# Transformer block with windowed attention, squared-ReLU MLP and spike counting

A Trainium2 kernel in raw Bass for eight cores, and a series of changes to it. Each change is traced through the code, then its result is given.

The kernel normalises 16 tiles of 128 tokens, turns them on the tensor engine, and forms gene and value projections that are kept in the large buffer `R1`. A loop over `NB` steps then runs scores, exponentials, masking, weighted sums, the output projection, the residual `x2`, a second normalisation and the first columns of the MLP as one software pipeline over tensor, scalar and vector engines. `second_matrix` applies the second MLP matrix, and `spikes` turns each result into a spike count by comparing it with five thresholds and adds the residual. All SBUF tensors lie at hand-chosen, often shared offsets, and PSUM is addressed by bank. Each engine runs its own program in order, and only counting semaphores order one engine's accesses against another's.

## The inputs

The reference program's inputs, by name, type and shape, before any split over the cores:

~~~text
L0_attn_x: float32 [8, 2048, 1024]
L0_attn_Wg: float32 [1024, 1024]
L0_attn_bg: float32 [1024]
L0_attn_Wv: float32 [1024, 1024]
L0_attn_bv: float32 [1024]
L0_attn_Wo: float32 [1024, 1024]
L0_attn_bo: float32 [1024]
L0_ffn_W_fc: float32 [4096, 1024]
L0_ffn_W_proj: float32 [1024, 4096]
~~~

## The kernel

This version passes the check below. Parts that the changes do not touch are left out, as marked.

~~~python
import contextlib
import numpy as np
import ml_dtypes
import concourse.bass as bass
import concourse.mybir as mybir
F32 = mybir.dt.float32
BF16 = mybir.dt.bfloat16
AF = mybir.ActivationFunctionType
ALU = mybir.AluOpType
AX = mybir.AxisListType.X
T, D, H, HD, FF = 2048, 1024, 16, 64, 4096
NT = T // 128
NC = D // 128
NF = FF // 128
BLK = 12288
NX = 7
ND = 32
BETA, THRESHOLD, NUM_STEPS = 0.9, 1.0, 5
CONST_VALS = [0.0, 1.0, 1e-8, 1e-5]
def spike_count(y):
    one, beta = np.float32(THRESHOLD), np.float32(BETA)
    mem, n = np.float32(0.0), 0
    for _ in range(NUM_STEPS):
        reset = np.float32(1.0) if mem - one > 0 else np.float32(0.0)
        mem = np.float32(np.float32(np.float32(beta * mem) + y) - reset * one)
        n += 1 if mem - one > 0 else 0
    return n
def spike_thresholds():
    found = []
    for k in range(1, NUM_STEPS + 1):
        lo, hi = 0, int(np.float32(4.0).view(np.int32))
        while hi - lo > 1:
            mid = (lo + hi) // 2
            if spike_count(np.int32(mid).view(np.float32)) >= k:
                hi = mid
            else:
                lo = mid
        found.append(float(np.int32(lo).view(np.float32)))
    return found
def build_core():
    nc = bass.Bass("TRN2", target_bir_lowering=False)
    xin = nc.dram_tensor("xin", [T, D], F32, kind="ExternalInput")
    wgT = nc.dram_tensor("wgT", [D, D], F32, kind="ExternalInput")
    wvT = nc.dram_tensor("wvT", [D, D], F32, kind="ExternalInput")
    woT = nc.dram_tensor("woT", [D, D], F32, kind="ExternalInput")
    wfcT = nc.dram_tensor("wfcT", [D, FF], F32, kind="ExternalInput")
    wprojT = nc.dram_tensor("wprojT", [FF, D], F32, kind="ExternalInput")
    bgo = nc.dram_tensor("bgo", [2, D], F32, kind="ExternalInput")
    bvp = nc.dram_tensor("bvp", [128, NC], F32, kind="ExternalInput")
    identb = nc.dram_tensor("identb", [128, 128], BF16, kind="ExternalInput")
    onesf = nc.dram_tensor("onesf", [128, 128], F32, kind="ExternalInput")
    onesb = nc.dram_tensor("onesb", [128, 64], BF16, kind="ExternalInput")
    w64 = nc.dram_tensor("w64", [128, 128], BF16, kind="ExternalInput")
    band = nc.dram_tensor("band", [128, 1024], BF16, kind="ExternalInput")
    constsI = nc.dram_tensor("constsI", [128, 4], F32, kind="ExternalInput")
    out = nc.dram_tensor("out", [T, D], F32, kind="ExternalOutput")
    x2d = nc.dram_tensor("x2d", [T, D], F32)
    xtd = nc.dram_tensor("xtd", [NT, 128, D], BF16)
    es = contextlib.ExitStack()
    def sem(name):
        return es.enter_context(nc.semaphore("sem_" + name))
    KB = 1024
    base = (nc.sbuf_base + 63) // 64 * 64
    def at(name, off, n, dt):
        return nc.alloc_sbuf_tensor_at(name, [128, n], dt, offset=base + off)
# ... lines 66 to 87 left out
    o = 5760
    bvrep = at("bvrep", o, 1024, BF16)
    bgB = at("bgB", o + 2 * KB, 1024, F32)
    cvec = at("cvec", o + 6 * KB, 1024, F32)
    xnTc = [at(f"xnT{i}", o + 6 * KB + 2 * KB * (i - 2), 1024, BF16) for i in range(2, 4)]
    cvh = at("cvh", o, 1024, BF16)
    frb = [at(f"frb{i}", o + 2 * KB * (i + 1), 512, F32) for i in range(3)]
    o += 10 * KB
    wo_sb = at("wo_sb", o, 8192, BF16)
    wpC = at("wpC", o, 8192, BF16)
    o += 16 * KB
    wg_sb = at("wg_sb", o, 8192, BF16)
    wv_sb = at("wv_sb", o + 16 * KB, 8192, BF16)
    wfcA = at("wfcA", o, 4 * 4096, BF16)
    o += 32 * KB
    R1 = at("R1", o, 4 * BLK, BF16)
    wfcB = at("wfcB", o, 4 * 4096, BF16)
    bo_sb = at("bo_sb", o + 2 * (3 * BLK + 8192 + 2048), 1024, F32)
    xe = [at(f"xe{i}", o + 2 * 3 * BLK + 4 * KB * i, 1024, F32) for i in range(4)]
    wpA = at("wpA", o + 32 * KB, 8 * 1024, BF16)
    wpB = at("wpB", o + 48 * KB, 12 * 1024, BF16)
    hA = at("hA", o + 72 * KB, 24 * 512, BF16)
    o += 96 * KB
    w = o
    xa = [at(f"xa{i}", w + 4 * KB * i, 1024, F32) for i in range(2)]
    w += 8 * KB
# ... lines 114 to 132 left out
    wpD = at("wpD", w, 4 * 1024, BF16)
    w += 8 * KB
    xr = [at(f"xr{i}", w + 4 * KB * i, 1024, F32) for i in range(2)]
    xT2b = at("xT2b", w, 4096, BF16)
    w += 8 * KB
    x2 = [at(f"x2{i}", w + 4 * KB * i, 1024, F32) for i in range(2)]
    x2r = [at(f"x2r{i}", w + 4 * KB * i, 1024, F32) for i in range(2)]
    w += 8 * KB
    rec = at("rec", w + 2 * KB, 512, F32)
    x2n = at("x2n", w + 4 * KB, 1024, BF16)
    xt2 = [at(f"xt2{i}", w + 6 * KB * i, 1024, BF16) for i in range(2)]
    ob = [at(f"ob{i}", w + 2 * KB * i, 512, F32) for i in range(3)]
    cnt = [at(f"cnt{i}", w + 6 * KB + KB * i, 512, BF16) for i in range(2)]
# ... lines 146 to 149 left out
    psT = [esb.enter_context(nc.psum_tensor(f"psT{i}", [128, 1024], BF16)) for i in range(2)]
    esb.close()
    ps = es.enter_context(nc.psum_tensor("ps", [128, 4096], F32))
    def bank(k, n=1):
        return ps[:, 512 * k:512 * (k + n)]
    SB = [6, 2]
    FB = [6, 7, 2, 3]
    YB = [4, 0]
# ... lines 158 to 176 left out
    s_Vh, s_vh = sem("Vh"), sem("vh")
    s_is, s_sm, s_scl, s_cm, s_cv = sem("is"), sem("sm"), sem("scl"), sem("cm"), sem("cv")
    s_S, s_e, s_m = sem("S"), sem("e"), sem("m")
    s_den, s_PV, s_ln, s_rec, s_pv = sem("den"), sem("PV"), sem("ln"), sem("rec"), sem("pv")
    s_xr = [sem("xr0"), sem("xr1")]
    s_O, s_x2, s_ch = sem("O"), sem("x2"), sem("ch")
    s_x2st = [sem("x2st0"), sem("x2st1")]
    s_mv2, s_bn2, s_lv2, s_rs2, s_x2n = (sem("mv2"), sem("bn2"), sem("lv2"), sem("rs2"),
                                         sem("x2n"))
    s_t2, s_xt2 = sem("t2"), sem("xt2")
    s_xst = [sem("xst0"), sem("xst1")]
    s_xT2 = {b: sem(f"xT2{b}") for b in range(1, 4)}
    s_F, s_r, s_h = sem("F"), sem("r"), sem("h")
# ... lines 190 to 194 left out
    CST = [(onesb_sb, onesb), (bvp_sb, bvp), (w64_sb, w64)]
    N_CST = 16 * (1 + len(CST))
    TH = spike_thresholds()
    def gT(t, c, r0, n=1):
        a = BLK * (t // 4) + 512 * c + 128 * (t % 4)
        return R1[r0:r0 + 64, a:a + 128 * n]
    def g2T(t, c, r0, n=1):
        a = BLK * (t // 4) + 4096 + 512 * c + 128 * (t % 4)
        return R1[r0:r0 + 64, a:a + 128 * n]
    def turned(t, second):
        a = BLK * (t // 4) + (4096 if second else 0)
        return R1[:, a:a + 4096].rearrange("p (c q) -> p c q", c=NC)[
            :, :, 128 * (t % 4):128 * (t % 4) + 128]
    def vtile(t):
        a = BLK * (t // 4) + 8192 + 1024 * (t % 4)
        return R1[:, a:a + 1024]
    def by_head(tensor, off, row):
        return bass.AP(tensor, off, [[row, 128], [1, H], [0, HD]])
    def heads(ap):
        return ap.rearrange("p (h d) -> p h d", h=H)
    def wfc(k, f):
        src, kk = (wfcA, k) if k < 4 else (wfcB, k - 4)
        return src[:, 4096 * kk + 128 * f:4096 * kk + 128 * f + 128]
    def wproj(f, nh):
        for src, f0, f1 in ((wpA, 0, 8), (wpB, 8, 20), (wpC, 20, 28), (wpD, 28, 32)):
            if f0 <= f < f1:
                return src[:, 1024 * (f - f0) + 512 * nh:1024 * (f - f0) + 512 * nh + 512]
    def hid(f):
        return hA[:, 512 * f:512 * f + 512] if f < 24 else hB[:, 512 * (f - 24):512 * (f - 23)]
    def scores(u):
        ap = bank(SB[u % 2], 2).rearrange("p (a k) -> p a k", a=2)
        return ap[:, :, 128:512] if u < 8 else ap
    def shares(tensor, u):
        ap = tensor[:].rearrange("p (a k) -> p a k", a=2)
        return ap[:, :, 128:512] if u < 8 else ap
    def x_tile(t):
        return xe[t - 2] if 2 <= t < 6 else xa[t % 2]
    def wait_x(engine, t):
        if 2 <= t < 6:
            engine.wait_ge(s_xe[t - 2], 16)
        else:
            engine.wait_ge(s_x[t % 2], 16 * (t // 2 + 1 if t < 2 else t // 2 - 1))
    def gene_bank(t, nh):
        return (1, 4)[nh] if t == 1 else 2 + nh
    def gene_count(t, nh):
        return {(0, 0): 1, (1, 0): 2, (0, 1): 3}.get((t, nh), 2 * t + nh + 1)
    V_ORDER = [(v, 0) for v in range(4)] + [(v, 1) for v in range(4)] + \
        [(v, nh) for v in range(4, NT - 3) for nh in range(2)]
    V_BEHIND = [0, 0, 0, 2, 3, 2, 1, 2, 2, 1, 2, 2, 1, 2, 2, 2]
    V_UNTIL = [sum(V_BEHIND[:t + 1]) for t in range(NT)]
    def values_at(t):
        return range(V_UNTIL[t] - V_BEHIND[t], V_UNTIL[t])
    def v_done(v):
        return V_ORDER.index((v, 1)) + 1
    def value_bank(i):
        return 4 + i % 2
    def wait_turned(engine, t, second):
        if second:
            engine.wait_ge(s_tg2[t % 2], 16 * (t // 2 + 1))
        else:
            engine.wait_ge(s_tg[t % 3], 16 * (t // 3 + 1))
    NB = 2 * (NT - 1) + 9 + 1
    def o_chunk(d):
        return d - 5 if 0 <= d - 5 < 2 * NT else None
    def x2_chunk(d):
        return d - 6 if 0 <= d - 6 < 2 * NT else None
    def at_step(d, first):
        return (d - first) // 2 if d >= first and (d - first) % 2 == 0 and \
            (d - first) // 2 < NT else None
    def early_f(d):
        return [2 * (d - ND), 2 * (d - ND) + 1] if d >= ND else []
    N_EARLY = 2 * (NB - ND)
    def sync_program(sp):
        sp.dma_start(out=xa[0][:], in_=xin[0:128, :]).then_inc(s_x[0], 16)
        sp.dma_start(out=con_sb[:], in_=constsI[:]).then_inc(s_con, 16)
        sp.dma_start(out=ident_sb[:], in_=identb[:]).then_inc(s_id, 16)
        sp.dma_start(out=bgB[0:1, :], in_=bgo[0:1, :]).then_inc(s_bg, 16)
        sp.dma_start(out=onesf_sb[:], in_=onesf[:]).then_inc(s_bg, 16)
        sp.dma_start(out=xa[1][:], in_=xin[128:256, :]).then_inc(s_x[1], 16)
# ... lines 274 to 278 left out
        def load_x(t):
            sp.wait_ge(s_xn, t - 1)
            sp.dma_start(out=x_tile(t)[:], in_=xin[128 * t:128 * (t + 1), :]
                         ).then_inc(s_xe[t - 2] if t < 6 else s_x[t % 2], 16)
        load_x(4)
        for t in range(2, NT + 2):
# ... lines 285 to 288 left out
            if t == 6:
                sp.dma_start(out=band_sb[:, 256:1024], in_=band[:, 256:1024]).then_inc(s_cst, 16)
                for dst, src in CST:
                    sp.dma_start(out=dst[:], in_=src[:]).then_inc(s_cst, 16)
            if t == 8:
                sp.dma_start(out=bo_sb[:], in_=bass.AP(bgo, D, [[0, 128], [1, D]])
                             ).then_inc(s_bo, 16)
            if 2 <= t <= NT + 1:
                q = t - 2
                sp.wait_ge(s_gh, q + 1)
                sp.dma_start_transpose(out=turned(q, False), in_=ghat[q % 3][:]
                                       ).then_inc(s_tg[q % 3], 16)
            if t >= 3:
                q = t - 3
                sp.wait_ge(s_g2, q + 1)
                sp.dma_start_transpose(out=turned(q, True), in_=gh2[q % 2][:]
                                       ).then_inc(s_tg2[q % 2], 16)
        sp.wait_ge(s_g2, NT)
        sp.dma_start_transpose(out=turned(NT - 1, True), in_=gh2[(NT - 1) % 2][:]
                               ).then_inc(s_tg2[(NT - 1) % 2], 16)
        def load_xr(tt):
            if tt >= 2:
                sp.wait_ge(s_x2, 2 * tt - 2)
            sp.dma_start(out=xr[tt % 2][:], in_=xin[128 * tt:128 * (tt + 1), :]
                         ).then_inc(s_xr[tt % 2], 16)
        def load_xT2(b):
            for i in range(2):
                sp.wait_ge(s_xst[i], 16 * 2 * b)
            if b >= 2:
                sp.wait_ge(s_F, NF * (b - 1))
            sp.dma_start(out=xT2[b % 2][:].rearrange("p (t k) -> p t k", t=4),
                         in_=xtd[4 * b:4 * b + 4, :, :].rearrange("t p k -> p t k")
                         ).then_inc(s_xT2[b], 16)
        def load_x2r(tt):
            if tt >= 2:
                sp.wait_ge(s_o, 2 * tt - 2)
            sp.wait_ge(s_x2st[tt % 2], 16 * (tt // 2 + 1))
            sp.dma_start(out=x2r[tt % 2][:], in_=x2d[128 * tt:128 * (tt + 1), :]
                         ).then_inc(s_x2r[tt % 2], 16)
        def store_xt(tt):
            sp.wait_ge(s_xt2, tt + 1)
            sp.dma_start(out=xtd[tt, :, :], in_=xt2[tt % 2][:]).then_inc(s_xst[tt % 2], 16)
        sp.wait_ge(s_V, 2 * NT - 4)
        sp.wait_ge(s_inv, NT)
        for t in range(NT - 3, NT):
            wait_turned(sp, t, False)
        for t in range(NT - 2, NT):
            wait_turned(sp, t, True)
        load_xr(0)
        load_xr(1)
        for tt in range(NT):
            sp.wait_ge(s_x2, 2 * tt + 2)
            if tt + 2 < NT:
                load_xr(tt + 2)
            sp.dma_start(out=x2d[128 * tt:128 * (tt + 1), :], in_=x2[tt % 2][:]
                         ).then_inc(s_x2st[tt % 2], 16)
            if tt - 1 >= 4:
                store_xt(tt - 1)
        store_xt(NT - 1)
        load_xT2(1)
        sp.wait_ge(s_x2n, NT)
        for i in range(2):
            sp.wait_ge(s_x2st[i], 16 * NT // 2)
        load_x2r(0)
        load_x2r(1)
        for tt in range(NT):
            if tt % 4 == 0 and tt // 4 + 2 < 4:
                load_xT2(tt // 4 + 2)
            for nh in range(2):
                n = 2 * tt + nh
                sp.wait_ge(s_o, n + 1)
                sp.dma_start(out=out[128 * tt:128 * (tt + 1), 512 * nh:512 * nh + 512],
                             in_=ob[n % 3][:]).then_inc(s_out[n % 3], 16)
            if tt + 2 < NT:
                load_x2r(tt + 2)
        for i in range(3):
            sp.wait_ge(s_out[i], 16 * len(range(i, 2 * NT, 3)))
    def gpsimd_program(gp):
        def load_cols(dst, src, nh, s):
            gp.dma_start(out=dst[:].rearrange("p (c d) -> p c d", c=NC)[:, :, 512 * nh:512 * nh + 512],
                         in_=src[:].rearrange("(c p) d -> p c d", p=128)[:, :, 512 * nh:512 * nh + 512]
                         ).then_inc(s, 16)
        for nh in range(2):
            load_cols(wg_sb, wgT, nh, s_wg[nh])
        gp.wait_ge(s_wg[1], 16)
        load_cols(wv_sb, wvT, 0, s_wv[0])
        gp.wait_ge(s_bd, 16)
        wait_x(gp, 3)
        wait_x(gp, 4)
        load_cols(wv_sb, wvT, 1, s_wv[1])
        def load_wfc(k):
            dst = wfcA[:, 4096 * k:4096 * (k + 1)] if k < 4 else wfcB[:, 4096 * (k - 4):4096 * (k - 3)]
            gp.dma_start(out=dst, in_=wfcT[128 * k:128 * (k + 1), :]).then_inc(s_wfc, 16)
        for t in range(NT):
            if t == NT - 1:
                gp.wait_ge(s_G, 2 * NT)
                load_wfc(0)
                load_wfc(1)
            if 5 <= t < 13:
                c = t - 5
                gp.dma_start(out=wo_sb[:, 1024 * c:1024 * c + 1024],
                             in_=woT[128 * c:128 * c + 128, :]).then_inc(s_wo, 16)
            gp.wait_ge(s_inv, t + 1)
            gp.wait_ge(s_gh, min(t + 2, NT))
            if t >= 2:
                wait_turned(gp, t - 2, True)
            gp.tensor_tensor(heads(gh2[t % 2][:]), heads(ghat[t % 3][:]),
                             by_head(inv_sb, H * t, 256), ALU.mult).then_inc(s_g2, 1)
        gp.wait_ge(s_PV, 4)
        gp.wait_ge(s_Vh, 4)
        load_wfc(2)
        gp.wait_ge(s_PV, 8)
        load_wfc(3)
        gp.wait_ge(s_PV, 12)
        load_wfc(4)
        gp.wait_ge(s_PV, 15)
        load_wfc(5)
        gp.wait_ge(s_PV, 18)
        load_wfc(6)
        gp.wait_ge(s_PV, 21)
        load_wfc(7)
        def load_wproj(dst, f0, f1, s):
            gp.dma_start(out=dst[:].rearrange("p (j d) -> p j d", d=1024),
                         in_=wprojT[128 * f0:128 * f1, :].rearrange("(j p) d -> p j d", p=128)
                         ).then_inc(s, 16)
        gp.wait_ge(s_PV, 28)
        load_wproj(wpA, 0, 8, s_wp[0])
        load_wproj(wpB, 8, 20, s_wp[1])
        gp.wait_ge(s_O, 2 * NT)
        load_wproj(wpC, 20, 28, s_wp[2])
        load_wproj(wpD, 28, 32, s_wp[3])
    def tensor_program(te):
        def turn(dst, src):
            for c in range(NC):
                mm = te.transpose(dst[:, 128 * c:128 * c + 128], src[:, 128 * c:128 * c + 128],
                                  ident_sb[:])
            return mm
        def turn_x(t):
            te.wait_ge(s_xn, t + 1)
            if t > 0:
                te.wait_ge(s_xT, t)
            turn(psT[0], xn[t % 2]).then_inc(s_trx, 1)
        def value_half(v, nh, at_bank):
            for k in range(NC):
                mm = te.matmul(bank(at_bank), xnT[v % NX][:, 128 * k:128 * k + 128],
                               wv_sb[:, 1024 * k + 512 * nh:1024 * k + 512 * nh + 512],
                               start=(k == 0), stop=(k == NC - 1))
            return mm
        def values(i):
            v, nh = V_ORDER[i]
            if v == 0:
                te.wait_ge(s_wv[nh], 16)
            if i == 0:
                te.wait_ge(s_g, 4)
            if i >= 2:
                te.wait_ge(s_vev, i - 1)
            value_half(v, nh, value_bank(i)).then_inc(s_V, 1)
        def last_values(v, nh):
            if v == NT - 3 and nh == 0:
                te.wait_ge(s_cv, 2)
            elif v == NT - 2:
                te.wait_ge(s_vev, 2 * NT - 5 + nh)
            elif v == NT - 1:
                te.wait_ge(s_vh, nh + 1)
            value_half(v, nh, nh).then_inc(s_Vh if v >= NT - 2 else s_V, 1)
        def genes(t, nh):
            if nh == 0:
                te.wait_ge(s_xT, t + 1)
            if t == 0:
                te.wait_ge(s_wg[nh], 16)
            elif (t, nh) == (1, 1):
                te.wait_ge(s_bb, 1)
            elif t == 2:
                te.wait_ge(s_g, (1, 3)[nh])
            elif t > 2:
                te.wait_ge(s_g, 2 * t - 1 + nh)
            for k in range(NC):
                mm = te.matmul(bank(gene_bank(t, nh)), xnT[t % NX][:, 128 * k:128 * k + 128],
                               wg_sb[:, 1024 * k + 512 * nh:1024 * k + 512 * nh + 512],
                               start=(k == 0), stop=(k == NC - 1))
            mm.then_inc(s_G, 1)
        def window(q):
            te.wait_ge(s_gh, q + 1)
            if q == 0:
                te.wait_ge(s_bs, 1)
            for nh in range(2):
                if q > 0:
                    te.wait_ge(s_pw, 2 * q - 1 + nh)
                    te.matmul(bank(6 + nh), bandm[:, 0:128],
                              ghat[(q - 1) % 3][:, 512 * nh:512 * nh + 512],
                              start=True, stop=False)
                te.matmul(bank(6 + nh), bandm[:, 128:256],
                          ghat[q % 3][:, 512 * nh:512 * nh + 512],
                          start=(q == 0), stop=True).then_inc(s_W, 1)
        te.wait_ge(s_id, 16)
        turn_x(0)
        te.wait_ge(s_bg, 32)
        for nh in range(2):
            mm = te.matmul(bank(4 + nh), onesf_sb[0:1, :], bgB[0:1, 512 * nh:512 * nh + 512],
                           start=True, stop=True)
        mm.then_inc(s_bm, 1)
        def constant_row(nh):
            if nh == 0:
                te.wait_ge(s_xT, NT)
                te.wait_ge(s_bvr, 1)
                te.wait_ge(s_wo, 16 * NC)
            for c in range(NC):
                mm = te.matmul(bank(nh), bvrep[:, 128 * c:128 * c + 128],
                               wo_sb[:, 1024 * c + 512 * nh:1024 * c + 512 * nh + 512],
                               start=(c == 0), stop=(c == NC - 1))
            mm.then_inc(s_cm, 1)
        genes(0, 0)
        turn_x(1)
        genes(1, 0)
        genes(0, 1)
        turn_x(2)
        genes(1, 1)
        genes(2, 0)
        genes(2, 1)
        turn_x(3)
        window(0)
        genes(3, 0)
        genes(3, 1)
        values(0)
        window(1)
        turn_x(4)
        values(1)
        genes(4, 0)
        genes(4, 1)
        window(2)
        values(2)
# ... lines 520 to 572 left out
        def weigh(d, what, dst, s):
            for k in range(2):
# ... lines 575 to 578 left out
                def lhs(t, a):
                    if what == "ones":
                        return onesb_sb[:]
                    return vtile(t)[:, 128 * p + 64 * a:128 * p + 64 * a + 64]
# ... lines 583 to 591 left out
                for a in range(2):
                    mm = te.matmul(dst[64 * a:64 * a + 64, c0 + 128:c0 + 256], lhs(qa + 1, a),
                                   e[:, 512 * a + 384:512 * a + 512], start=False, stop=True,
                                   tile_position=(0, 64 * a))
            mm.then_inc(s, 1)
        def first_matrix(F):
            b, f = F // NF, F % NF
            if F == 0:
                te.wait_ge(s_wfc, 16 * NC)
            if f == 0:
                if b == 0:
                    te.wait_ge(s_xt2, 4)
                else:
                    te.wait_ge(s_xT2[b], 16)
            if F >= 4:
                te.wait_ge(s_r, F - 3)
            elif F == 0:
                te.wait_ge(s_e, 2 * ND)
            for k in range(NC):
                if b == 0:
# ... lines 612 to 614 left out
                mm = te.matmul(bank(FB[F % 4]), wfc(k, f), rhs, start=(k == 0),
                               stop=(k == NC - 1))
            mm.then_inc(s_F, 1)
        def second_matrix(b):
            for tti in range(4):
                tt = 4 * b + tti
                y0 = YB[tt % 2]
                if tt == 0:
                    te.wait_ge(s_pv, ND)
                    te.wait_ge(s_ln, ND)
                if tt == 1:
                    te.wait_ge(s_x2, 2 * NT)
                    te.wait_ge(s_xt2, NT)
                if tt >= 2:
                    te.wait_ge(s_y, 2 * tt - 2)
                order = [(f, nh) for f in range(NF) for nh in range(2)]
                if tt == NT - 1:
                    order = [(f, nh) for nh in range(2) for f in range(NF)]
                for f, nh in order:
                    if tti == 0 and nh == 0:
                        te.wait_ge(s_h, NF * b + f + 1)
                    if tt == 0 and nh == 0 and f in (0, 8, 20, 28):
                        te.wait_ge(s_wp[(0, 8, 20, 28).index(f)], 16)
                    mm = te.matmul(bank(y0 + nh), hid(f)[:, 128 * tti:128 * tti + 128],
                                   wproj(f, nh), start=(f == 0), stop=(f == NF - 1))
                    if f == NF - 1:
                        mm.then_inc(s_pj, 1)
        score(0)
        score(1)
        last_values(NT - 3, 1)
        for d in range(NB):
            oc = o_chunk(d)
            if oc is not None:
# ... lines 648 to 655 left out
                if nh == 1 and tt >= 2:
                    te.wait_ge(s_xt2, tt - 1)
                te.matmul(bank(nh), w64_sb[:], cvh[:, 512 * nh:512 * nh + 512], start=True,
                          stop=False)
                for c in range(NC):
                    mm = te.matmul(bank(nh),
                                   pvT[g % 2][:, 256 * c + 128 * (tt % 2):256 * c + 128 * (tt % 2) + 128],
                                   wo_sb[:, 1024 * c + 512 * nh:1024 * c + 512 * nh + 512],
                                   start=False, stop=(c == NC - 1))
                mm.then_inc(s_O, 1)
            if d < ND and 2 * d + 2 < 2 * ND:
                score(2 * d + 2)
            tt = at_step(d, 9)
            if tt is not None:
                te.wait_ge(s_x2n, tt + 1)
                te.wait_ge(s_x2, min(2 * NT, 2 * tt + 4))
                turn(psT[1], x2n).then_inc(s_t2, 1)
            if d < ND:
                if 2 * d + 3 < 2 * ND:
# ... lines 675 to 695 left out
    def vector_program(ve):
        def stats(t):
            src = x_tile(t)
            wait_x(ve, t)
            if t >= 2:
                ve.wait_ge(s_mv, t - 1)
            for i in range(2):
                ve.bn_stats(st6[t % 2][:, 6 * i:6 * i + 6], src[:, 512 * i:512 * i + 512]
                            ).then_inc(s_bn, 1)
            ve.wait_ge(s_bn, 2 * t + 2)
            ve.bn_aggr(mv[:, 2 * (t % 4):2 * (t % 4) + 2], st6[t % 2][:]).then_inc(s_mv, 1)
        def shift(t):
            m = mv[:, 2 * (t % 4):2 * (t % 4) + 1]
            ve.wait_ge(s_rs, t + 1)
            ve.scalar_tensor_tensor(m, m, -1.0, rstd[:, t % 4:t % 4 + 1], ALU.mult, ALU.mult
                                    ).then_inc(s_nm, 1)
# ... lines 712 to 715 left out
        def added(t, nh):
            ve.wait_ge(s_G, gene_count(t, nh))
            if t >= 2:
                ve.wait_ge(s_sq, t - 1)
                ve.wait_ge(s_gh, t - 1)
            ve.tensor_tensor(g_sb[t % 2][:, 512 * nh:512 * nh + 512], bank(gene_bank(t, nh)),
                             bgB[:, 512 * nh:512 * nh + 512], ALU.add).then_inc(s_g, 1)
        def lengths(t):
            ve.wait_ge(s_sq, t + 1)
            ve.tensor_reduce(ssq[:, 16 * (t % 2):16 * (t % 2) + 16], heads(gsq[:]), AX, ALU.add
                             ).then_inc(s_ssq, 1)
        def unit_genes(t):
            ve.wait_ge(s_rq, t + 1)
            if t >= 3:
                ve.wait_ge(s_W, 2 * (t - 1))
                ve.wait_ge(s_g2, t - 2)
                wait_turned(ve, t - 3, False)
            ve.tensor_tensor(heads(ghat[t % 3][:]), heads(g_sb[t % 2][:]),
                             by_head(rq, 16 * (t % 2), 32), ALU.mult).then_inc(s_gh, 1)
        def products(q):
            for nh in range(2):
                ve.wait_ge(s_W, 2 * q + nh + 1)
                ve.wait_ge(s_ge, q)
                ve.tensor_tensor(prod[:, 512 * nh:512 * nh + 512], bank(6 + nh),
                                 ghat[q % 3][:, 512 * nh:512 * nh + 512], ALU.mult
                                 ).then_inc(s_pw, 1)
        def summed(q):
            ve.wait_ge(s_pw, 2 * q + 2)
            if q >= 2:
                ve.wait_ge(s_inv, q - 1)
            ve.tensor_reduce(gene[:, 16 * (q % 2):16 * (q % 2) + 16], heads(prod[:]), AX, ALU.add
                             ).then_inc(s_ge, 1)
# ... lines 748 to 818 left out
        for a in range(2):
            ve.tensor_scalar(scale2[64 * a:64 * a + 64, :],
                             irec[64 * a:64 * a + 64, :].rearrange("p (c a) -> p a c", a=2)[:, a, :],
                             0.5, None, ALU.mult).then_inc(s_sm, 1)
        ve.wait_ge(s_sm, 4)
        def scaled(u):
            g, p = u // 8, u % 8
            if g % 2 == 0 and u < 2 * ND:
                if p == 0:
                    for t in range(2 * g, 2 * g + 4):
                        wait_turned(ve, t, False)
                a = BLK * (g // 2) + 512 * p
                ve.tensor_scalar(R1[:, a:a + 512], R1[:, a:a + 512], scale2[:, p:p + 1], None,
                                 ALU.mult).then_inc(s_scl, 1)
        for u in range(4):
            scaled(u)
        def masked(u):
            ve.wait_ge(s_e, u + 1)
            e = shares(e_sb[u % 4], u)
            ve.tensor_tensor(e, e, shares(band_sb, u), ALU.mult).then_inc(s_m, 1)
        def squared(F):
            b, f = F // NF, F % NF
            ve.wait_ge(s_r, F + 1)
            if f == 0 and b > 0:
                ve.wait_ge(s_pj, 8 * b)
            ve.tensor_tensor(hid(f), frb[F % 3][:], frb[F % 3][:], ALU.mult).then_inc(s_h, 1)
        for d in range(NB):
            if d < ND:
# ... lines 847 to 849 left out
                scaled(2 * d + 5)
            oc = x2_chunk(d)
            if oc is not None:
                tt, nh = oc // 2, oc % 2
                ve.wait_ge(s_O, oc + 1)
                ve.wait_ge(s_xr[tt % 2], 16 * (tt // 2 + 1))
                if tt >= 2:
                    ve.wait_ge(s_x2st[tt % 2], 16 * (tt // 2))
                ve.tensor_tensor(x2[tt % 2][:, 512 * nh:512 * nh + 512], bank(nh),
                                 xr[tt % 2][:, 512 * nh:512 * nh + 512], ALU.add).then_inc(s_x2, 1)
            if 0 < d <= ND:
                q = d - 1
                g = q // 4
                if q == 0:
                    ve.wait_ge(s_V, 2 * NT - 4)
                elif q == 4:
                    ve.wait_ge(s_Vh, 4)
# ... lines 867 to 870 left out
                ve.tensor_tensor(pvT[g % 2][:, 512 * (q % 4):512 * (q % 4) + 512], bank(4), rec[:],
                                 ALU.mult).then_inc(s_pv, 1)
            if 1 <= d <= 4:
                n = d - 1
                ve.wait_ge(s_Vh, n + 1)
                ve.wait_ge(s_cv, 2)
                ve.tensor_copy(vtile(NT - 2 + n // 2)[:, 512 * (n % 2):512 * (n % 2) + 512],
                               bank(n % 2)).then_inc(s_vh, 1)
            if d == 2:
                ve.tensor_copy(cvh[:], cvec[:]).then_inc(s_ch, 1)
# ... lines 881 to 885 left out
            if tt is not None:
                ve.wait_ge(s_x2, 2 * tt + 2)
                if tt >= 2:
                    ve.wait_ge(s_mv2, tt - 1)
                else:
                    ve.wait_ge(s_mv, NT)
                for i in range(2):
                    ve.bn_stats(st6[tt % 2][:, 6 * i:6 * i + 6], x2[tt % 2][:, 512 * i:512 * i + 512]
                                ).then_inc(s_bn2, 1)
                ve.wait_ge(s_bn2, 2 * tt + 2)
                ve.bn_aggr(mv[:, 2 * (tt % 4):2 * (tt % 4) + 2], st6[tt % 2][:]).then_inc(s_mv2, 1)
            tt = at_step(d, 8)
            if tt is not None:
                ve.wait_ge(s_rs2, tt + 1)
                if tt > 0:
                    ve.wait_ge(s_t2, tt)
                ve.tensor_scalar(x2n[:], x2[tt % 2][:], mv[:, 2 * (tt % 4):2 * (tt % 4) + 1],
                                 rstd[:, tt % 4:tt % 4 + 1], ALU.subtract, ALU.mult
                                 ).then_inc(s_x2n, 1)
            for f in early_f(d):
                squared(f)
        def spikes(tt, nh):
            n = 2 * tt + nh
            y = bank(YB[tt % 2] + nh)
            ve.wait_ge(s_pj, n + 1)
            ve.tensor_scalar(cnt[n % 2][:], y, TH[0], None, ALU.is_gt).then_inc(s_c, 1)
            for k in range(1, NUM_STEPS):
                ve.wait_ge(s_c, 4 * n + k)
                if k == 1 and n > 0:
                    ve.wait_ge(s_o, n)
                op = ve.scalar_tensor_tensor(cnt[(n + k) % 2][:], y, TH[k], cnt[(n + k - 1) % 2][:],
                                             ALU.is_gt, ALU.add)
                op.then_inc(s_c if k < NUM_STEPS - 1 else s_y, 1)
            ve.wait_ge(s_y, n + 1)
            ve.wait_ge(s_x2r[tt % 2], 16 * (tt // 2 + 1))
            if n >= 3:
                ve.wait_ge(s_out[n % 3], 16 * (n // 3))
            ve.scalar_tensor_tensor(ob[n % 3][:], cnt[(n + NUM_STEPS - 1) % 2][:], 1.0 / NUM_STEPS,
                                    x2r[tt % 2][:, 512 * nh:512 * nh + 512], ALU.mult, ALU.add
                                    ).then_inc(s_o, 1)
        for b in range(4):
            for f in range(NF):
                if b > 0 or f >= N_EARLY:
                    squared(NF * b + f)
            if b == 0:
                for i in range(2):
                    ve.wait_ge(s_xst[i], 16 * 6)
                ve.wait_ge(s_t2, NT)
            for tti in range(4):
                for nh in range(2):
                    spikes(4 * b + tti, nh)
    def scalar_program(sc):
        sc.wait_ge(s_con, 16)
        def rstd_of(t, s_in, s_mid, s_done):
            sc.wait_ge(s_in, t + 1)
            sc.activation(lnv[:, t % 4:t % 4 + 1], mv[:, 2 * (t % 4) + 1:2 * (t % 4) + 2], AF.Ln,
                          bias=1e-5).then_inc(s_mid, 1)
            sc.wait_ge(s_mid, t + 1)
            sc.activation(rstd[:, t % 4:t % 4 + 1], lnv[:, t % 4:t % 4 + 1], AF.Exp, scale=-0.5
                          ).then_inc(s_done, 1)
        def out_x(t):
            sc.wait_ge(s_trx, t + 1)
            if t >= NX:
                sc.wait_ge(s_V, v_done(t - NX))
            sc.activation(xnT[t % NX][:], psT[0][:], AF.Identity).then_inc(s_xT, 1)
        def out_v(i):
            v, nh = V_ORDER[i]
            sc.wait_ge(s_V, i + 1)
            sc.activation(vtile(v)[:, 512 * nh:512 * nh + 512], bank(value_bank(i)),
                          AF.Identity).then_inc(s_vev, 1)
        def normed(t):
            sc.wait_ge(s_nm, t + 1)
            if t >= 2:
                sc.wait_ge(s_trx, t - 1)
            sc.activation(xn[t % 2][:], x_tile(t)[:], AF.Identity,
                          bias=mv[:, 2 * (t % 4):2 * (t % 4) + 1], scale=rstd[:, t % 4:t % 4 + 1]
                          ).then_inc(s_xn, 1)
# ... lines 963 to 965 left out
        sc.wait_ge(s_bm, 1)
        sc.activation(bgB[:], bank(4, 2), AF.Identity).then_inc(s_bb, 1)
        rstd_of(1, s_mv, s_lv, s_rs)
        normed(1)
        def unit(t):
            sc.wait_ge(s_ssq, t + 1)
            sc.activation(lnq[:], ssq[:, 16 * (t % 2):16 * (t % 2) + 16], AF.Ln, bias=1e-8
                          ).then_inc(s_lq, 1)
            sc.wait_ge(s_lq, t + 1)
            sc.activation(rq[:, 16 * (t % 2):16 * (t % 2) + 16], lnq[:], AF.Exp, scale=-0.5
                          ).then_inc(s_rq, 1)
        def inverse(q):
            ln = lni[:, 16 * (q % 2):16 * (q % 2) + 16]
            sc.wait_ge(s_ge, q + 1)
            sc.activation(ln, gene[:, 16 * (q % 2):16 * (q % 2) + 16], AF.Ln, bias=1.0
                          ).then_inc(s_li, 1)
            sc.wait_ge(s_li, q + 1)
            sc.activation(inv_sb[:, H * q:H * (q + 1)], ln, AF.Exp, scale=-1.0
                          ).then_inc(s_inv, 1)
        def squares(t):
            sc.wait_ge(s_g, 4 if t == 1 else 2 * t + 2 if t else 3)
            if t > 0:
                sc.wait_ge(s_ssq, t)
            sc.activation(gsq[:], g_sb[t % 2][:], AF.Square).then_inc(s_sq, 1)
        out_x(1)
        rstd_of(2, s_mv, s_lv, s_rs)
# ... lines 992 to 1014 left out
        out_x(5)
        unit(3)
        squares(4)
        inverse(2)
        rstd_of(6, s_mv, s_lv, s_rs)
        out_v(4)
        normed(6)
        unit(4)
        inverse(3)
        for t in range(5, NT):
            if t + 2 < NT:
                rstd_of(t + 2, s_mv, s_lv, s_rs)
            if t + 1 < NT:
                out_x(t + 1)
            squares(t)
            if t + 2 < NT:
                normed(t + 2)
            unit(t)
            inverse(t - 1)
# ... lines 1034 to 1038 left out
        def last_v(nh):
            sc.wait_ge(s_V, 2 * (NT - 3) + nh + 1)
            sc.activation(vtile(NT - 3)[:, 512 * nh:512 * nh + 512], bank(nh), AF.Identity
                          ).then_inc(s_vev, 1)
        def exps(u):
            sc.wait_ge(s_S, u + 1)
            if u == 0:
                sc.wait_ge(s_xn, NT)
            if u >= 4:
                sc.wait_ge(s_PV, u // 2 - 1)
            sc.activation(shares(e_sb[u % 4], u), scores(u), AF.Exp).then_inc(s_e, 1)
        def relu(F):
            sc.wait_ge(s_F, F + 1)
            if F >= 3:
                sc.wait_ge(s_h, F - 2)
            sc.activation(frb[F % 3][:], bank(FB[F % 4]), AF.Relu).then_inc(s_r, 1)
        for d in range(NB):
            if d < ND:
                exps(2 * d)
                exps(2 * d + 1)
            if d == 0:
                last_v(0)
                last_v(1)
            if 0 < d <= ND:
                q = d - 1
                sc.wait_ge(s_den, q + 1)
                if q > 0:
                    sc.wait_ge(s_pv, q)
                else:
                    sc.wait_ge(s_inv, NT)
                    for t in range(NT - 3, NT):
                        wait_turned(sc, t, False)
                    sc.wait_ge(s_g2, NT)
                sc.activation(rec[:], bank(5), AF.Ln).then_inc(s_ln, 1)
                sc.wait_ge(s_ln, q + 1)
                sc.activation(rec[:], rec[:], AF.Exp, scale=-1.0).then_inc(s_rec, 1)
            tt = at_step(d, 8)
            if tt is not None:
                rstd_of(tt, s_mv2, s_lv2, s_rs2)
            tt = at_step(d, 9)
            if tt is not None:
                sc.wait_ge(s_t2, tt + 1)
                if tt < 4:
                    dst = xT2a[:].rearrange("p (c q) -> p c q", c=NC)[:, :, 128 * tt:128 * tt + 128]
                    sc.activation(dst, psT[1][:].rearrange("p (c q) -> p c q", c=NC), AF.Identity
                                  ).then_inc(s_xt2, 1)
                else:
                    if tt >= 6:
                        sc.wait_ge(s_xst[tt % 2], 16 * ((tt - 4) // 2))
                    sc.activation(xt2[tt % 2][:], psT[1][:], AF.Identity).then_inc(s_xt2, 1)
            for f in early_f(d):
                relu(f)
        for F in range(N_EARLY, 4 * NF):
            relu(F)
    block = es.enter_context(nc.Block())
    block.sync(sync_program)
# ... lines 1095 to 1099 left out
def prep_inputs(xb, Wg, bg, Wv, bv, Wo, bo, W_fc, W_proj):
# ... lines 1101 to 1105 left out
    return {
# ... lines 1107 to 1118 left out
        "band": np.tile(band, (1, 4)).astype(bf),
        "constsI": np.tile(np.array([CONST_VALS], dtype=f32), (128, 1)),
# ... lines 1121 to 1139 left out
~~~

## The check

Each version is built for the chip and then run in the instruction-level simulator with its race detector on. The run must end, and the outputs must be finite and agree with the reference within bounds. A version can fail by a data race (a PSUM bank conflict among them), a semaphore race, a deadlock, NaN or inf, wrong values, a read of memory that it has not written, or a refusal by the build. The simulator fills memory that was never written with NaN and refuses most reads of bytes that still belong to an earlier tile.

## Change 1, to the kernel above

~~~diff
--- before.py
+++ after.py
@@ -1018,13 +1018,14 @@
         inverse(2)
         rstd_of(6, s_mv, s_lv, s_rs)
         out_v(4)
+        out_x(6)
         normed(6)
         unit(4)
         inverse(3)
         for t in range(5, NT):
             if t + 2 < NT:
                 rstd_of(t + 2, s_mv, s_lv, s_rs)
-            if t + 1 < NT:
+            if t > 5 and t + 1 < NT:
                 out_x(t + 1)
             squares(t)
             if t + 2 < NT:
~~~

The change moves `out_x(6)` out of the loop over `t` in `scalar_program` to a place between `out_v(4)` and `normed(6)`. Two things are to be checked: whether the `s_trx` count that `out_x(6)` awaits can be reached from what is issued ahead of it, and whether `xnT[6]` and each later slot are still written once, in the order that `s_xT` counts.

`out_x(6)` opens with `sc.wait_ge(s_trx, t + 1)`, a count of 7. Only `turn_x` raises `s_trx`, by 1 per tile, and `turn_x(t)` opens with `te.wait_ge(s_xn, t + 1)`. The seventh increment is therefore that of `turn_x(6)`, which needs `s_xn` at 7. `s_xn` rises by 1 in each `normed(t)`, and its seventh increment belongs to `normed(6)`, which now stands on the line below `out_x(6)`.

The scalar program runs in order, so nothing below a wait is issued before the wait is met. With `normed(0)` to `normed(5)` done, `s_xn` is 6 and `s_trx` can reach 6. The scalar engine waits in `out_x(6)` for 7, the tensor engine waits in `turn_x(6)` for `s_xn` at 7, and `normed(6)` sits behind the scalar wait. The circle is closed. `unit(4)` and `inverse(3)` sit behind it too, so the vector and GpSimd programs starve.

The slots themselves are in order. The guard `if t > 5 and t + 1 < NT` drops only `out_x(6)` from the loop, and `out_x(7)` to `out_x(15)` follow once each.

Verdict: it deadlocks.

Result: the version deadlocked.

~~~text
DeadlockException: Deadlock detected!
simulate(): machine quiescent with 5 timeline(s) still parked — deadlock:
  Core 0: ACT waits for PE, PE waits for ACT.
  Core 0: ACT is stuck at I-7556 (EventSemaphore, just before kernel.py:950): sem_trx (Sem128) is 6 and must be >= 7. PE I-819 (Matmult, kernel.py:423) would add 1, but comes 9 instructions after I-810, where PE is stuck; 9 more instructions would add to it.
  Core 0: PE is stuck at I-810 (EventSemaphore, just before kernel.py:423): sem_xn (Sem127) is 6 and must be >= 7. ACT I-7560 (Activation, kernel.py:960) would add 1, but comes 4 instructions after I-7556, where ACT is stuck; 9 more instructions would add to it.
[cut]
~~~

## Change 2, to the kernel above

~~~diff
--- before.py
+++ after.py
@@ -1052,9 +1052,21 @@
             if F >= 3:
                 sc.wait_ge(s_h, F - 2)
             sc.activation(frb[F % 3][:], bank(FB[F % 4]), AF.Relu).then_inc(s_r, 1)
+        def out_t(tt):
+            sc.wait_ge(s_t2, tt + 1)
+            if tt < 4:
+                dst = xT2a[:].rearrange("p (c q) -> p c q", c=NC)[:, :, 128 * tt:128 * tt + 128]
+                sc.activation(dst, psT[1][:].rearrange("p (c q) -> p c q", c=NC), AF.Identity
+                              ).then_inc(s_xt2, 1)
+            else:
+                if tt >= 6:
+                    sc.wait_ge(s_xst[tt % 2], 16 * ((tt - 4) // 2))
+                sc.activation(xt2[tt % 2][:], psT[1][:], AF.Identity).then_inc(s_xt2, 1)
         for d in range(NB):
             if d < ND:
                 exps(2 * d)
+                if at_step(d, 10) is not None:
+                    out_t(at_step(d, 10))
                 exps(2 * d + 1)
             if d == 0:
                 last_v(0)
@@ -1075,17 +1087,8 @@
             tt = at_step(d, 8)
             if tt is not None:
                 rstd_of(tt, s_mv2, s_lv2, s_rs2)
-            tt = at_step(d, 9)
-            if tt is not None:
-                sc.wait_ge(s_t2, tt + 1)
-                if tt < 4:
-                    dst = xT2a[:].rearrange("p (c q) -> p c q", c=NC)[:, :, 128 * tt:128 * tt + 128]
-                    sc.activation(dst, psT[1][:].rearrange("p (c q) -> p c q", c=NC), AF.Identity
-                                  ).then_inc(s_xt2, 1)
-                else:
-                    if tt >= 6:
-                        sc.wait_ge(s_xst[tt % 2], 16 * ((tt - 4) // 2))
-                    sc.activation(xt2[tt % 2][:], psT[1][:], AF.Identity).then_inc(s_xt2, 1)
+            if d >= ND - 1 and at_step(d, 9) is not None:
+                out_t(at_step(d, 9))
             for f in early_f(d):
                 relu(f)
         for F in range(N_EARLY, 4 * NF):
~~~

The change puts the copy out of `psT[1]` into `out_t` and, for tiles 0 to 10, issues it one step later, between `exps(2 * d)` and `exps(2 * d + 1)`. Two things are to be checked: whether the two `at_step` conditions issue `out_t` once per tile in order, and whether the tensor engine's `s_xt2` wait before writing `bank(1)` can always be met.

`out_t` has two call sites. `at_step(d, 10)` stands under `if d < ND`, so it gives tiles 0 to 10 at d = 10, 12, ..., 30. `at_step(d, 9)` is admitted for `d >= ND - 1`, so it gives tiles 11 to 15 at d = 31, 33, ..., 39, and `NB` is 40. Each tile is copied once and in order, so `s_xt2` counts tiles.

The wait `te.wait_ge(s_xt2, tt - 1)` belongs to half 1 of tile tt, at step D = 2 * tt + 6. Up to D = 30 the copy it needs, `out_t(tt - 2)`, stands at scalar step D, and only `exps(2 * D)` has newly moved ahead of it. That call awaits `score(2 * D)`, issued at step D - 1, and `s_PV` at D - 1.

`score(2 * D + 2)` overwrites banks 6 and 7, which `exps(2 * D)` reads, so in the race-free kernel those D - 1 products are issued ahead of that score. Only the output matmuls lie between the `s_xt2` wait and the score, so the products precede the wait too. `out_t` itself awaits the turn of step D - 1. Tile 11 is copied at step 31, ahead of the wait at step 32. No circle forms.

Verdict: it passes the check.

Result: the version passed the check.

## Change 3, on top of change 2

This one passes the check and is taken as given; later changes start from it.

~~~diff
--- before.py
+++ after.py
@@ -91,6 +91,7 @@
     cvec = at("cvec", o + 6 * KB, 1024, F32)
     xnTc = [at(f"xnT{i}", o + 6 * KB + 2 * KB * (i - 2), 1024, BF16) for i in range(2, 4)]
     cvh = at("cvh", o, 1024, BF16)
+    x2c = at("x2c", o + 2 * KB, 1024, F32)
     frb = [at(f"frb{i}", o + 2 * KB * (i + 1), 512, F32) for i in range(3)]
     o += 10 * KB
     wo_sb = at("wo_sb", o, 8192, BF16)
@@ -136,6 +137,7 @@
     xT2b = at("xT2b", w, 4096, BF16)
     w += 8 * KB
     x2 = [at(f"x2{i}", w + 4 * KB * i, 1024, F32) for i in range(2)]
+    x2.append(x2c)
     x2r = [at(f"x2r{i}", w + 4 * KB * i, 1024, F32) for i in range(2)]
     w += 8 * KB
     rec = at("rec", w + 2 * KB, 512, F32)
@@ -180,7 +182,7 @@
     s_den, s_PV, s_ln, s_rec, s_pv = sem("den"), sem("PV"), sem("ln"), sem("rec"), sem("pv")
     s_xr = [sem("xr0"), sem("xr1")]
     s_O, s_x2, s_ch = sem("O"), sem("x2"), sem("ch")
-    s_x2st = [sem("x2st0"), sem("x2st1")]
+    s_x2st = [sem(f"x2st{i}") for i in range(3)]
     s_mv2, s_bn2, s_lv2, s_rs2, s_x2n = (sem("mv2"), sem("bn2"), sem("lv2"), sem("rs2"),
                                          sem("x2n"))
     s_t2, s_xt2 = sem("t2"), sem("xt2")
@@ -253,6 +255,9 @@
             engine.wait_ge(s_tg2[t % 2], 16 * (t // 2 + 1))
         else:
             engine.wait_ge(s_tg[t % 3], 16 * (t // 3 + 1))
+    X2_AT = [tt % 3 for tt in range(12)] + [0, 1, 0, 1]
+    def x2_stores(tt):
+        return 16 * X2_AT[:tt + 1].count(X2_AT[tt])
     NB = 2 * (NT - 1) + 9 + 1
     def o_chunk(d):
         return d - 5 if 0 <= d - 5 < 2 * NT else None
@@ -322,7 +327,7 @@
         def load_x2r(tt):
             if tt >= 2:
                 sp.wait_ge(s_o, 2 * tt - 2)
-            sp.wait_ge(s_x2st[tt % 2], 16 * (tt // 2 + 1))
+            sp.wait_ge(s_x2st[X2_AT[tt]], x2_stores(tt))
             sp.dma_start(out=x2r[tt % 2][:], in_=x2d[128 * tt:128 * (tt + 1), :]
                          ).then_inc(s_x2r[tt % 2], 16)
         def store_xt(tt):
@@ -340,15 +345,15 @@
             sp.wait_ge(s_x2, 2 * tt + 2)
             if tt + 2 < NT:
                 load_xr(tt + 2)
-            sp.dma_start(out=x2d[128 * tt:128 * (tt + 1), :], in_=x2[tt % 2][:]
-                         ).then_inc(s_x2st[tt % 2], 16)
+            sp.dma_start(out=x2d[128 * tt:128 * (tt + 1), :], in_=x2[X2_AT[tt]][:]
+                         ).then_inc(s_x2st[X2_AT[tt]], 16)
             if tt - 1 >= 4:
                 store_xt(tt - 1)
         store_xt(NT - 1)
         load_xT2(1)
         sp.wait_ge(s_x2n, NT)
-        for i in range(2):
-            sp.wait_ge(s_x2st[i], 16 * NT // 2)
+        for tt in range(11, NT):
+            sp.wait_ge(s_x2st[X2_AT[tt]], x2_stores(tt))
         load_x2r(0)
         load_x2r(1)
         for tt in range(NT):
@@ -853,10 +858,12 @@
                 tt, nh = oc // 2, oc % 2
                 ve.wait_ge(s_O, oc + 1)
                 ve.wait_ge(s_xr[tt % 2], 16 * (tt // 2 + 1))
-                if tt >= 2:
-                    ve.wait_ge(s_x2st[tt % 2], 16 * (tt // 2))
-                ve.tensor_tensor(x2[tt % 2][:, 512 * nh:512 * nh + 512], bank(nh),
+                if tt >= 3:
+                    ve.wait_ge(s_x2st[X2_AT[tt]], x2_stores(tt) - 16)
+                ve.tensor_tensor(x2[X2_AT[tt]][:, 512 * nh:512 * nh + 512], bank(nh),
                                  xr[tt % 2][:, 512 * nh:512 * nh + 512], ALU.add).then_inc(s_x2, 1)
+            for f in early_f(d - 1):
+                squared(f)
             if 0 < d <= ND:
                 q = d - 1
                 g = q // 4
@@ -890,7 +897,7 @@
                 else:
                     ve.wait_ge(s_mv, NT)
                 for i in range(2):
-                    ve.bn_stats(st6[tt % 2][:, 6 * i:6 * i + 6], x2[tt % 2][:, 512 * i:512 * i + 512]
+                    ve.bn_stats(st6[tt % 2][:, 6 * i:6 * i + 6], x2[X2_AT[tt]][:, 512 * i:512 * i + 512]
                                 ).then_inc(s_bn2, 1)
                 ve.wait_ge(s_bn2, 2 * tt + 2)
                 ve.bn_aggr(mv[:, 2 * (tt % 4):2 * (tt % 4) + 2], st6[tt % 2][:]).then_inc(s_mv2, 1)
@@ -899,11 +906,9 @@
                 ve.wait_ge(s_rs2, tt + 1)
                 if tt > 0:
                     ve.wait_ge(s_t2, tt)
-                ve.tensor_scalar(x2n[:], x2[tt % 2][:], mv[:, 2 * (tt % 4):2 * (tt % 4) + 1],
+                ve.tensor_scalar(x2n[:], x2[X2_AT[tt]][:], mv[:, 2 * (tt % 4):2 * (tt % 4) + 1],
                                  rstd[:, tt % 4:tt % 4 + 1], ALU.subtract, ALU.mult
                                  ).then_inc(s_x2n, 1)
-            for f in early_f(d):
-                squared(f)
         def spikes(tt, nh):
             n = 2 * tt + nh
             y = bank(YB[tt % 2] + nh)
@@ -923,6 +928,8 @@
             ve.scalar_tensor_tensor(ob[n % 3][:], cnt[(n + NUM_STEPS - 1) % 2][:], 1.0 / NUM_STEPS,
                                     x2r[tt % 2][:, 512 * nh:512 * nh + 512], ALU.mult, ALU.add
                                     ).then_inc(s_o, 1)
+        for f in early_f(NB - 1):
+            squared(f)
         for b in range(4):
             for f in range(NF):
                 if b > 0 or f >= N_EARLY:
@@ -1049,6 +1056,8 @@
             sc.activation(shares(e_sb[u % 4], u), scores(u), AF.Exp).then_inc(s_e, 1)
         def relu(F):
             sc.wait_ge(s_F, F + 1)
+            if F == 0:
+                sc.wait_ge(s_x2st[2], x2_stores(11))
             if F >= 3:
                 sc.wait_ge(s_h, F - 2)
             sc.activation(frb[F % 3][:], bank(FB[F % 4]), AF.Relu).then_inc(s_r, 1)
~~~

## Change 4, on top of change 3

~~~diff
--- before.py
+++ after.py
@@ -269,6 +269,13 @@
     def early_f(d):
         return [2 * (d - ND), 2 * (d - ND) + 1] if d >= ND else []
     N_EARLY = 2 * (NB - ND)
+    N_PART = 2 * NT + 1
+    def part(n):
+        if n < 2 * NT - 1:
+            return n // 2, n % 2, 0, 512
+        return NT - 1, 1, 256 * (n - 2 * NT + 1), 256 * (n - 2 * NT + 2)
+    def part_bank(n):
+        return YB[part(n)[0] % 2] + part(n)[1] if n < N_PART - 1 else FB[2]
     def sync_program(sp):
         sp.dma_start(out=xa[0][:], in_=xin[0:128, :]).then_inc(s_x[0], 16)
         sp.dma_start(out=con_sb[:], in_=constsI[:]).then_inc(s_con, 16)
@@ -359,15 +366,15 @@
         for tt in range(NT):
             if tt % 4 == 0 and tt // 4 + 2 < 4:
                 load_xT2(tt // 4 + 2)
-            for nh in range(2):
-                n = 2 * tt + nh
+            for n in range(2 * tt, 2 * tt + 2 if tt < NT - 1 else N_PART):
+                nh, q0, q1 = part(n)[1:]
                 sp.wait_ge(s_o, n + 1)
-                sp.dma_start(out=out[128 * tt:128 * (tt + 1), 512 * nh:512 * nh + 512],
-                             in_=ob[n % 3][:]).then_inc(s_out[n % 3], 16)
+                sp.dma_start(out=out[128 * tt:128 * (tt + 1), 512 * nh + q0:512 * nh + q1],
+                             in_=ob[n % 3][:, q0:q1]).then_inc(s_out[n % 3], 16)
             if tt + 2 < NT:
                 load_x2r(tt + 2)
         for i in range(3):
-            sp.wait_ge(s_out[i], 16 * len(range(i, 2 * NT, 3)))
+            sp.wait_ge(s_out[i], 16 * len(range(i, N_PART, 3)))
     def gpsimd_program(gp):
         def load_cols(dst, src, nh, s):
             gp.dma_start(out=dst[:].rearrange("p (c d) -> p c d", c=NC)[:, :, 512 * nh:512 * nh + 512],
@@ -632,10 +639,19 @@
                     te.wait_ge(s_xt2, NT)
                 if tt >= 2:
                     te.wait_ge(s_y, 2 * tt - 2)
-                order = [(f, nh) for f in range(NF) for nh in range(2)]
-                if tt == NT - 1:
-                    order = [(f, nh) for nh in range(2) for f in range(NF)]
-                for f, nh in order:
+                if tt >= NT - 2:
+                    for n in range(2 * tt, 2 * tt + 2 if tt == NT - 2 else N_PART):
+                        nh, q0, q1 = part(n)[1:]
+                        if n == N_PART - 1:
+                            te.wait_ge(s_r, 4 * NF)
+                        for f in range(NF):
+                            mm = te.matmul(bank(part_bank(n))[:, q0:q1],
+                                           hid(f)[:, 128 * tti:128 * tti + 128],
+                                           wproj(f, nh)[:, q0:q1], start=(f == 0),
+                                           stop=(f == NF - 1))
+                        mm.then_inc(s_pj, 1)
+                    continue
+                for f, nh in [(f, nh) for f in range(NF) for nh in range(2)]:
                     if tti == 0 and nh == 0:
                         te.wait_ge(s_h, NF * b + f + 1)
                     if tt == 0 and nh == 0 and f in (0, 8, 20, 28):
@@ -909,24 +925,25 @@
                 ve.tensor_scalar(x2n[:], x2[X2_AT[tt]][:], mv[:, 2 * (tt % 4):2 * (tt % 4) + 1],
                                  rstd[:, tt % 4:tt % 4 + 1], ALU.subtract, ALU.mult
                                  ).then_inc(s_x2n, 1)
-        def spikes(tt, nh):
-            n = 2 * tt + nh
-            y = bank(YB[tt % 2] + nh)
+        def spikes(n):
+            tt, nh, q0, q1 = part(n)
+            y = bank(part_bank(n))[:, q0:q1]
             ve.wait_ge(s_pj, n + 1)
-            ve.tensor_scalar(cnt[n % 2][:], y, TH[0], None, ALU.is_gt).then_inc(s_c, 1)
+            ve.tensor_scalar(cnt[n % 2][:, q0:q1], y, TH[0], None, ALU.is_gt).then_inc(s_c, 1)
             for k in range(1, NUM_STEPS):
                 ve.wait_ge(s_c, 4 * n + k)
                 if k == 1 and n > 0:
                     ve.wait_ge(s_o, n)
-                op = ve.scalar_tensor_tensor(cnt[(n + k) % 2][:], y, TH[k], cnt[(n + k - 1) % 2][:],
-                                             ALU.is_gt, ALU.add)
+                op = ve.scalar_tensor_tensor(cnt[(n + k) % 2][:, q0:q1], y, TH[k],
+                                             cnt[(n + k - 1) % 2][:, q0:q1], ALU.is_gt, ALU.add)
                 op.then_inc(s_c if k < NUM_STEPS - 1 else s_y, 1)
             ve.wait_ge(s_y, n + 1)
             ve.wait_ge(s_x2r[tt % 2], 16 * (tt // 2 + 1))
             if n >= 3:
                 ve.wait_ge(s_out[n % 3], 16 * (n // 3))
-            ve.scalar_tensor_tensor(ob[n % 3][:], cnt[(n + NUM_STEPS - 1) % 2][:], 1.0 / NUM_STEPS,
-                                    x2r[tt % 2][:, 512 * nh:512 * nh + 512], ALU.mult, ALU.add
+            ve.scalar_tensor_tensor(ob[n % 3][:, q0:q1], cnt[(n + NUM_STEPS - 1) % 2][:, q0:q1],
+                                    1.0 / NUM_STEPS,
+                                    x2r[tt % 2][:, 512 * nh + q0:512 * nh + q1], ALU.mult, ALU.add
                                     ).then_inc(s_o, 1)
         for f in early_f(NB - 1):
             squared(f)
@@ -938,9 +955,8 @@
                 for i in range(2):
                     ve.wait_ge(s_xst[i], 16 * 6)
                 ve.wait_ge(s_t2, NT)
-            for tti in range(4):
-                for nh in range(2):
-                    spikes(4 * b + tti, nh)
+            for n in range(8 * b, 8 * b + 8 if b < 3 else N_PART):
+                spikes(n)
     def scalar_program(sc):
         sc.wait_ge(s_con, 16)
         def rstd_of(t, s_in, s_mid, s_done):
~~~

The change computes the halves of the last two tiles one after another and splits the final half into two 256-column parts, the last in bank `FB[2]`. Two things are to be checked: whether bank `FB[2]` has no pending reader or writer when the last part starts, and whether the `s_out`, `s_o`, `s_c` and `s_y` counts fit `N_PART` parts.

`part(32)` is tile 15, half 1, columns 256 to 512, and `part_bank(32)` is `FB[2]`, bank 2. `first_matrix` writes that bank for F % 4 = 2, last at F = 126, and `relu(126)` reads it. The part first awaits `s_r` at 4 * NF = 128, which counts every `relu`. Tile 12 had already awaited `s_h` at 128 for f = 31, so every F was written, read and squared, and the wait is met without help from later work. Part 31 lies in bank 1 and part 30 in bank 0, so the vector engine reads bank 1 while bank 2 is written. `s_y` at 28 frees banks 0 and 1 from tile 13.

`N_PART` is 33. Each `spikes(n)` raises `s_c` four times and `s_y` and `s_o` once, which fits the waits for 4 * n + k, n + 1 and n. `s_pj` rises once per part, in order. Part 32 reuses `ob[2]` after 16 * 10 on `s_out[2]`, the ten stores n = 2, 5, ..., 29. At the end each `s_out` holds 11 stores, as `len(range(i, N_PART, 3))` expects. Parts 31 and 32 store columns 512 to 768 and 768 to 1024, so the row is complete.

Verdict: it passes the check.

Result: the version passed the check.
